# A change to a kernel

A Trainium2 kernel in Tile. Each change is traced through the code before it is run; then its result is given, and at the end why.

## The reference

~~~python
import numpy as np
import jax
import jax.numpy as jnp
def _softmax(x, axis=-1):
    return jax.nn.softmax(x, axis=axis)
def _gelu(x):
    return jax.nn.gelu(x, approximate=True)
def _silu(x):
    return jax.nn.silu(x)
def _sigmoid(x):
    return jax.nn.sigmoid(x)
def _layernorm(x, axis=-1, eps=1e-05):
    m = jnp.mean(x, axis=axis, keepdims=True)
    v = jnp.var(x, axis=axis, keepdims=True)
    return (x - m) / jnp.sqrt(v + eps)
def _scatter_add(tgt, idx, src, axis=0):
    return tgt.at[idx].add(src)
def _segment_sum(src, seg, n):
    return jax.ops.segment_sum(src, seg, n)
kernel_name = 'mk_sandwich_d1_jaxref_r8_67650f'
def setup_inputs(seed: int=0):
    np.random.seed(seed)
    _w = jnp.asarray
    def _L0_attn_setup():
        import jax, jax.numpy as jnp
        import numpy as np
        B, T, C = (4, 512, 256)
        key = jax.random.key(seed)
        k0, k1, k2, k3 = jax.random.split(key, 4)
        s = 0.02
        x = jax.random.normal(k0, (B, T, C), jnp.float32)
        W_act = jax.random.normal(k1, (C, 2 * C), jnp.float32) * s
        W_val = jax.random.normal(k2, (C, C), jnp.float32) * s
        W_rec = jax.random.normal(k3, (C, 2 * C), jnp.float32) * s
        return {'x': x, 'W_act': W_act, 'W_val': W_val, 'W_rec': W_rec}
    _L0_attn_in = _L0_attn_setup()
    def _L0_ffn_setup():
        import jax, jax.numpy as jnp
        import numpy as np
        B, S, H = (2, 64, 256)
        E, I, K = (64, 176, 6)
        NS = 2
        SH_I = I * NS
        key = jax.random.key(seed)
        ks = jax.random.split(key, 6)
        s = 0.02
        return {'hidden_states': jax.random.normal(ks[0], (B, S, H), jnp.float32), 'gate_w': jax.random.normal(ks[1], (E, H), jnp.float32) * s, 'experts_w1': jax.random.normal(ks[2], (E, I, H), jnp.float32) * s, 'experts_w2': jax.random.normal(ks[3], (E, H, I), jnp.float32) * s, 'shared_gate_up': jax.random.normal(ks[4], (2 * SH_I, H), jnp.float32) * s, 'shared_down': jax.random.normal(ks[5], (H, SH_I), jnp.float32) * s}
    _L0_ffn_in = _L0_ffn_setup()
    _d = {'L0_attn_x': _L0_attn_in['x'], 'L0_attn_W_act': _L0_attn_in['W_act'], 'L0_attn_W_val': _L0_attn_in['W_val'], 'L0_attn_W_rec': _L0_attn_in['W_rec'], 'L0_ffn_gate_w': _L0_ffn_in['gate_w'], 'L0_ffn_experts_w1': _L0_ffn_in['experts_w1'], 'L0_ffn_experts_w2': _L0_ffn_in['experts_w2'], 'L0_ffn_shared_gate_up': _L0_ffn_in['shared_gate_up'], 'L0_ffn_shared_down': _L0_ffn_in['shared_down']}
    _x0 = _d['L0_attn_x']
    _d['L0_attn_x'] = jax.random.normal(jax.random.fold_in(jax.random.key(seed), 1), (2, 512, 256), dtype=_x0.dtype)
    del _x0
    return _d
def reference(L0_attn_x, L0_attn_W_act, L0_attn_W_val, L0_attn_W_rec, L0_ffn_gate_w, L0_ffn_experts_w1, L0_ffn_experts_w2, L0_ffn_shared_gate_up, L0_ffn_shared_down):
    def _L0_attn_ref(x, W_act, W_val, W_rec):
        import jax, jax.numpy as jnp
        import numpy as np
        B, T, C = (4, 512, 256)
        Bx, Tx, Cx = x.shape
        shifted = jnp.concatenate([jnp.zeros_like(x[:, :1]), x[:, :-1]], axis=1)
        ct = jnp.concatenate([shifted, x], axis=-1)
        xv = jax.nn.sigmoid(jax.nn.relu(jnp.einsum('btk,ck->btc', ct, W_act)))
        z = xv.reshape(Bx, Tx, Cx // 2, 2)
        re, im = (z[..., 0], z[..., 1])
        mag = jnp.sqrt(re * re + im * im)
        m = jax.lax.cummax(mag, axis=1)
        re, im = (re / m, im / m)
        def cmul(a, b):
            ar, ai = a
            br, bi = b
            return (ar * br - ai * bi, ar * bi + ai * br)
        re_p, im_p = jax.lax.associative_scan(cmul, (re, im), axis=1)
        kv = jnp.stack([re_p, im_p], axis=-1).reshape(Bx, Tx, Cx)
        r = jax.nn.sigmoid(jax.nn.relu(jnp.einsum('btk,ck->btc', ct, W_rec)))
        return jnp.einsum('btk,ck->btc', kv, W_val) * r ** 4
    def _L0_ffn_ref(hidden_states, gate_w, experts_w1, experts_w2, shared_gate_up, shared_down):
        import jax, jax.numpy as jnp
        import numpy as np
        B, S, H = (2, 64, 256)
        E, I, K = (64, 176, 6)
        NS = 2
        SH_I = I * NS
        orig_shape = hidden_states.shape
        x = hidden_states.reshape(-1, orig_shape[-1])
        router_logits = x @ gate_w.T
        probs = jax.nn.softmax(router_logits, axis=-1)
        topk_w, topk_idx = jax.lax.top_k(probs, K)
        topk_w = topk_w / jnp.sum(topk_w, axis=-1, keepdims=True)
        combine = jnp.sum(jax.nn.one_hot(topk_idx, E, dtype=x.dtype) * topk_w[..., None], axis=1)
        h = jax.nn.silu(jnp.einsum('th,eih->tei', x, experts_w1))
        y = jnp.einsum('tei,ehi->teh', h, experts_w2)
        routed_out = jnp.einsum('teh,te->th', y, combine)
        gu = x @ shared_gate_up.T
        g, u = jnp.split(gu, 2, axis=-1)
        shared_out = jax.nn.silu(g) * u @ shared_down.T
        return (routed_out + shared_out).reshape(orig_shape)
    x = L0_attn_x
    x = x + _layernorm(_L0_attn_ref(_layernorm(x, axis=-1), L0_attn_W_act, L0_attn_W_val, L0_attn_W_rec), axis=-1)
    x = x + _layernorm(_L0_ffn_ref(_layernorm(x, axis=-1), L0_ffn_gate_w, L0_ffn_experts_w1, L0_ffn_experts_w2, L0_ffn_shared_gate_up, L0_ffn_shared_down), axis=-1)
    return x
_drawn_inputs = setup_inputs
def setup_inputs(seed=0):
    import zlib
    import numpy as np
    out = dict(_drawn_inputs(seed))
    spreads = {}
    factors = {}
    for name, (base, spread) in spreads.items():
        noise = np.random.default_rng([zlib.crc32(name.encode()), seed]).standard_normal(out[name].shape)
        drawn = base * np.exp(spread * noise) if base else spread * noise
        out[name] = jnp.asarray(drawn.astype(out[name].dtype))
    for name, factor in factors.items():
        out[name] = (out[name] * factor).astype(out[name].dtype)
    return out
~~~

## The kernel

This version passes the check below. Parts that the changes do not touch are left out, as marked.

~~~python
from contextlib import ExitStack
from itertools import cycle
import concourse.bass as bass
import concourse.tile as tile
from concourse import mybir
from concourse.bass import ts
from concourse.masks import make_identity
from concourse._compat import with_exitstack
F32 = mybir.dt.float32
BF16 = mybir.dt.bfloat16
I32 = mybir.dt.int32
U32 = mybir.dt.uint32
AF = mybir.ActivationFunctionType
ALU = mybir.AluOpType
AX = mybir.AxisListType
P = 128
B, T, C = 2, 512, 256
NT = B * T
NTT = NT // P
TPB = T // P
KC = C // P
E, I, TOPK = 64, 176, 6
IB = I - P
SH = 352
EPS = 1e-5
SH_CHUNKS = [(0, 128), (128, 128), (256, 96)]
CAP = NT
NOV = NT * TOPK // P
FLOAT = 1
G = 2
NG = E // G
DEST = C + E
ROW = DEST + E
WROW = 2 * I + C
HALF = P // 2
SEL = 131072.0
MAGIC = 12582912.0
NEG = -3.0e38
GONE = -3.3e38
FAR = 1048576.0
ORDERED = {mybir.EngineType.PE, mybir.EngineType.DVE, mybir.EngineType.Activation, mybir.EngineType.SP}
BEHIND = mybir.DependencyInfo(mybir.DependencyClass.NoSync, mybir.DependencyReason.DATA)
SYNC = mybir.DependencyInfo(mybir.DependencyClass.Sync, mybir.DependencyReason.DATA)
@with_exitstack
def block_kernel(ctx: ExitStack, tc, x, w_act, w_rec, w_val, gate, wa, wb, wb_one, sh_gu, sh_dn, out):
    nc = tc.nc
    const = ctx.enter_context(tc.tile_pool(name="const", bufs=1))
    data = ctx.enter_context(tc.tile_pool(name="data", bufs=1))
    stat = ctx.enter_context(tc.tile_pool(name="stat", bufs=4))
    FIRST, SECOND = 11, 8
    PAIR = G * WROW + C
    wpool = ctx.enter_context(tc.tile_pool(name="wpool", bufs=FIRST))
    arena = data.tile([P, SECOND * PAIR], F32, name="arena")
    carved = 0
    def carve(*shape):
        nonlocal carved
        size = 1
        for d in shape:
            size *= d
        assert carved + size <= SECOND * PAIR
        names = [f"d{i}" for i in range(len(shape))]
        t = arena[:, carved : carved + size].rearrange(
            f"p ({' '.join(names)}) -> p {' '.join(names)}", **dict(zip(names, shape))
        )
        carved += size
        return t
    dram = ctx.enter_context(tc.tile_pool(name="dram", bufs=1, space=bass.MemoryType.DRAM))
    ps = ctx.enter_context(tc.tile_pool(name="ps", bufs=6, space=bass.MemoryType.PSUM))
    mix_stack = ExitStack()
    work = mix_stack.enter_context(tc.tile_pool(name="work", bufs=2))
    mix = mix_stack.enter_context(tc.tile_pool(name="mix", bufs=1))
    x_sb = data.tile([P, NTT, C], F32, name="x_sb")
    w_act_sb = carve(4, C)
    w_rec_sb = carve(4, C)
    r4 = carve(NTT, C)
    for i in range(0, NTT, 2):
        nc.sync.dma_start(
# ... lines 78 to 83 left out
    xnT = mix.tile([P, KC, B, T + 1], F32, name="xnT")
    w_val_sb = const.tile([P, 2, C], F32, name="w_val_sb")
    nc.sync.dma_start(w_val_sb, w_val.rearrange("r p c -> p r c"))
    gate_sb = const.tile([P, KC, E], F32, name="gate_sb")
    nc.sync.dma_start(gate_sb, gate.rearrange("(k p) e -> p k e", p=P))
    sh_gu_sb = const.tile([P, KC, 2 * SH], F32, name="sh_gu_sb")
    sh_dn_sb = carve(len(SH_CHUNKS), C)
    weights = {}
    def load_weights(g):
        n = g % (FIRST + SECOND)
        if n < FIRST:
            w = wpool.tile([P, PAIR], F32, tag="w", name="w_sb")
        else:
            w = arena[:, (n - FIRST) * PAIR : (n - FIRST + 1) * PAIR]
        wa_sb = w[:, : G * WROW].rearrange("p (g r) -> p g r", g=G)
        nc.sync.dma_start(wa_sb, wa[g * G : (g + 1) * G].rearrange("g p r -> p g r"))
        wb_sb = w[:HALF + IB, G * WROW :]
        nc.sync.dma_start(wb_sb, wb[g])
        weights[g] = (wa_sb, wb_sb)
    ident = const.tile([P, P], F32, name="ident")
    make_identity(nc, ident)
    eps_sb = const.tile([P, 1], F32, name="eps_sb")
    nc.gpsimd.memset(eps_sb, EPS)
    upper = const.tile([P, P], BF16, name="upper")
    nc.gpsimd.memset(upper, 1.0)
    nc.gpsimd.affine_select(
        out=upper, in_=upper, compare_op=ALU.is_ge, fill=0.0, base=0, pattern=[[1, P]],
        channel_multiplier=-1,
    )
    ones = const.tile([P, P], BF16, name="ones")
    nc.gpsimd.memset(ones, 1.0)
    big = const.tile([P, P], BF16, name="big")
    nc.gpsimd.memset(big, 0.0)
    nc.gpsimd.affine_select(
        out=big, in_=big, compare_op=ALU.not_equal, fill=SEL, base=0, pattern=[[-1, P]],
        channel_multiplier=1,
    )
    iota_i = carve(P).bitcast(I32)
    nc.gpsimd.iota(iota_i, pattern=[[1, P]], base=0, channel_multiplier=0)
    iota_f = const.tile([P, P], F32, name="iota_f")
    nc.gpsimd.tensor_copy(iota_f, iota_i)
    part_i = const.tile([P, 1], I32, name="part_i")
    nc.gpsimd.iota(part_i, pattern=[[0, 1]], base=0, channel_multiplier=1)
    part_f = const.tile([P, 1], F32, name="part_f")
    nc.gpsimd.tensor_copy(part_f, part_i)
    where = const.tile([P, NTT, 2], BF16, name="where")
    nc.gpsimd.tensor_scalar(where[:, :, 0], iota_f[:, :NTT], 1.0, None, ALU.add)
    nc.gpsimd.tensor_copy(where[:, :, 1], part_f.to_broadcast([P, NTT]))
    ecap = const.tile([P, E], BF16, name="ecap")
    nc.gpsimd.memset(ecap, 0.0)
    nc.gpsimd.tensor_scalar(ecap[0:1, :], iota_f[0:1, :E], float(CAP), None, ALU.mult)
    blank = const.tile([P, ROW], F32, name="blank")
    nc.gpsimd.memset(blank[:, :DEST], 0.0)
    nc.gpsimd.iota(blank[:, DEST:].bitcast(I32), pattern=[[0, E]], base=int(FAR), channel_multiplier=0)
    xs_d = dram.tile([E * CAP, ROW], F32, name="xs_d")
    xs_v = xs_d.rearrange("(e r) c -> r e c", e=E)
    for e in range(0, E, 16):
        nc.sync.dma_start(xs_v[:P, e : e + 16, :], blank.unsqueeze(1).to_broadcast([P, 16, ROW]))
    nc.sync.dma_start(sh_gu_sb, sh_gu.rearrange("(k p) j -> p k j", p=P))
    for j, (o, n) in enumerate(SH_CHUNKS):
        nc.sync.dma_start(sh_dn_sb[:n, j, :], sh_dn[o : o + n, :])
    tok_d = dram.tile([NT, ROW], F32, name="tok_d")
    tok_v = tok_d.rearrange("(i p) c -> p i c", p=P)
    for g in range(FIRST):
        load_weights(g)
    first_i = const.tile([P, NTT], I32, name="first_i")
    for i in range(NTT):
        nc.gpsimd.iota(
            first_i[:, i : i + 1],
            pattern=[[0, 1]],
            base=TOPK * i * P - 1,
            channel_multiplier=TOPK,
        )
    first_f = const.tile([P, NTT], F32, name="first_f")
    nc.gpsimd.tensor_copy(first_f, first_i)
    y_d = dram.tile([NT * TOPK, C], F32, name="y_d")
    y_sh = data.tile([P, NTT, C], F32, name="y_sh")
    order = ExitStack()
    order.enter_context(tc.manual_schedule(engines=ORDERED))
    def inverse_root(var, n, tag):
        r = stat.tile([P, n], F32, tag=tag, name=tag)
        nc.scalar.activation(r, var, AF.Ln, bias=eps_sb)
        nc.scalar.activation(r, r, AF.Exp, scale=-0.5)
        return r
    def logs():
        nc.scalar.preload_act_table_set("natural_log_exp_and_others")
    def measured(src, mv):
        st = stat.tile([P, 6], F32, tag="st", name="st")
        nc.vector.bn_stats(st, src)
        nc.vector.bn_aggr(mv, st)
    H = T // 2
    NPC = NT // H
    TPC = H // P
    nc.gpsimd.memset(xnT[:, :, :, 0:1], 0.0)
    zs = [mix.tile([P, 2, H + 1], F32, name=f"z{c}") for c in range(NPC)]
    mv1s, xns = {}, {}
    def norm_measure(c):
        mv = mv1s[c] = stat.tile([P, TPC, 2], F32, tag="mv", name="mv")
        for j in range(TPC):
            measured(x_sb[:, c * TPC + j, :], mv[:, j, :])
    def norm_apply(c):
        mv = mv1s.pop(c)
        rstd = inverse_root(mv[:, :, 1], TPC, "rstd2")
        xn = xns[c] = work.tile([P, TPC, C], F32, tag="xn", name="xn", bufs=NPC)
        for j in range(TPC):
            nc.vector.tensor_scalar(
                xn[:, j, :], x_sb[:, c * TPC + j, :], mv[:, j, 0:1], rstd[:, j : j + 1],
                ALU.subtract, ALU.mult,
            )
    def to_channels(c):
        b, u = divmod(c, 2)
        xn = xns.pop(c)
        pt = ps.tile([P, KC, H], F32, tag="ps", name="pt")
        for k in range(KC):
            for i in range(TPC):
                nc.tensor.transpose(pt[:, k, ts(i, P)], xn[:, i, ts(k, P)], ident)
        nc.scalar.copy(xnT[:, :, b, 1 + u * H : 1 + (u + 1) * H], pt)
    sqs, cms, rms = {}, {}, {}
    def project_z(c):
        b, u = divmod(c, 2)
        pz = ps.tile([P, 2, H], F32, tag="ps", name="pz")
# ... lines 205 to 215 left out
        sq = sqs[c] = mix.tile([P, 2, H], F32, tag="sq", name="sq", bufs=3)
        nc.scalar.activation(sq, zs[c][:, :, 1 : 1 + H], AF.Square)
    prs = {}
    def project_r(c):
        b, u = divmod(c, 2)
        pr = prs[c] = ps.tile([P, TPC, C], F32, tag="pr", name="pr", bufs=1)
# ... lines 222 to 231 left out
    def gate_sigmoid(c):
        pr = prs.pop(c)
        rr = r4[:, c * TPC : (c + 1) * TPC, :]
        nc.scalar.activation(rr, pr, AF.Sigmoid)
        nc.scalar.activation(rr, rr, AF.Square)
        nc.scalar.activation(rr, rr, AF.Square)
    def gate_logs(c):
        pr = prs.pop(c)
        rr = r4[:, c * TPC : (c + 1) * TPC, :]
        nc.scalar.activation(rr, pr, AF.Relu)
        yield
        nc.scalar.activation(rr, rr, AF.Exp, scale=-1.0)
        yield
        nc.scalar.activation(rr, rr, AF.Ln, bias=1.0)
        yield
        nc.scalar.activation(rr, rr, AF.Exp, scale=-4.0)
        yield
    class Turns:
        def __init__(self):
            self.clock, self.streams, self.last = 0.0, [], None
        def add(self, gen, ready=0.0, place=None, urgent=False):
            place = len(self.streams) if place is None else place
            self.streams.insert(place, [gen, self.clock + ready, None, urgent])
# ... lines 255 to 274 left out
    def spent(n):
        return 0.16 + n / 960
    def largest(c):
        sq = sqs[c]
        nc.vector.tensor_scalar(sq[:, 1, :], sq[:, 1, :], 0.25, None, ALU.max)
        yield spent(H / 2)
        nc.vector.scalar_tensor_tensor(sq[:, 0, :], sq[:, 0, :], 0.25, sq[:, 1, :], ALU.max, ALU.add)
        yield spent(H)
        cm = cms[c] = mix.tile([P, H], F32, tag="cm", name="cm", bufs=3)
        nc.vector.tensor_tensor_scan(
            cm, sq[:, 0, :], sq[:, 0, :], cms[c - 1][:, H - 1 :] if c % 2 else 0.0, ALU.max, ALU.max
        )
        yield spent(2 * H)
    def roots(c):
        sq, cm = sqs[c], cms[c]
        rm = rms[c] = mix.tile([P, H], F32, tag="rm", name="rm", bufs=2)
        nc.scalar.activation(sq[:, 1, :], cm, AF.Ln)
        nc.scalar.activation(rm, sq[:, 1, :], AF.Exp, scale=-0.5)
        nc.scalar.activation(sq[:, 1, :], rm, AF.Square)
    def divide(c):
        sq, cm, rm = sqs.pop(c), cms[c], rms.pop(c)
        nc.vector.scalar_tensor_tensor(sq[:, 0, :], sq[:, 1, :], -0.5, cm, ALU.mult, ALU.mult)
        yield spent(H)
        nc.vector.scalar_tensor_tensor(rm, sq[:, 0, :], 1.5, rm, ALU.add, ALU.mult)
        yield spent(H)
        zc = zs[c][:, :, 1 : 1 + H]
        nc.vector.scalar_tensor_tensor(
            zc, zc, 0.5, rm.unsqueeze(1).to_broadcast([P, 2, H]), ALU.max, ALU.mult
        )
        yield spent(2 * H)
    def times(dst, low):
        shape = list(dst.shape)
        m = mix.tile([P, 2 * H], F32, tag="m", name="m", bufs=2)
# ... lines 308 to 311 left out
        for u in range(2):
            h = m[:, u * H : u * H + 2 * size]
            if len(shape) == 3:
                h = h.rearrange("p (r n) -> p r n", r=2)
            else:
                h = h.rearrange("p (r n h) -> p r n h", r=2, n=shape[2])
            nc.vector.tensor_mul(h, dst, low[:, u : u + 1].to_broadcast(shape))
            halves.append(h)
        yield 2 * spent(2 * size) - 0.08
        nc.vector.tensor_sub(dst[:, 0], halves[0][:, 0], halves[1][:, 1])
        nc.vector.tensor_add(dst[:, 1], halves[0][:, 1], halves[1][:, 0])
        yield 2 * spent(size) - 0.08
    LEVELS = 3
    W = 1 << LEVELS
    def product(c):
        zc = zs[c]
        for k in range(LEVELS):
            h = 1 << k
            v = zc[:, :, 1 : 1 + H].rearrange("p r (n w) -> p r n w", w=2 * h)
            yield from times(v[:, :, :, 2 * h - 1], v[:, :, :, h - 1])
        if c % 2:
            yield from times(zc[:, :, W : W + 1], zc[:, :, 0:1])
        ends = zc[:, :, 1 : 1 + H].rearrange("p r (n w) -> p r n w", w=W)[:, :, :, W - 1]
        for k in range(H.bit_length() - 1 - LEVELS):
            h = 1 << k
            v = ends.rearrange("p r (n w h) -> p r n w h", w=2, h=h)
            yield from times(v[:, :, :, 1, :], v[:, :, :, 0, h - 1 : h])
        if not c % 2:
            nc.scalar.copy(zs[c + 1][:, :, 0:1], zc[:, :, H : H + 1])
        for k in reversed(range(LEVELS)):
            h = 1 << k
            o = 0 if c % 2 else 2 * h
            yield from times(zc[:, :, o + h : 1 + H : 2 * h], zc[:, :, o : 1 + H - h : 2 * h])
    def chain(*parts):
        for part in parts:
            yield from part
    def in_one_go(steps):
        for _ in steps:
            pass
    x2T = mix.tile([P, KC, NT], F32, name="x2T")
    hsh = carve(len(SH_CHUNKS), NT)
    tok = carve(NTT, ROW)
    sel = data.tile([P, NTT, E], BF16, name="sel")
    lg = data.tile([P, NTT, E + 10], F32, name="lg")
    nc.gpsimd.memset(lg[:, :, E : E + 2], NEG)
    none_sel = const.tile([P, E], BF16, name="none_sel")
    nc.gpsimd.memset(none_sel, 0.0)
    rank = data.tile([P, NTT, E], F32, name="rank")
    slot_i = data.tile([P, NTT, TOPK], I32, name="slot_i")
    shift = data.tile([P, NTT], F32, name="shift")
    idle = carve(448)[:1]
    cnt = ps.tile([P, E], F32, tag="cnt", name="cnt", bufs=1)
    scatters = []
    queue = []
    def in_turn(ins):
        if queue:
            tc.add_manual_dep(ins, queue[-1].name, BEHIND, reason="order on GpSimd")
        queue.append(ins)
    def values(t):
        c, j = divmod(t, TPC)
        pv = ps.tile([P, C], F32, tag="ps", name="pv")
        for ri in range(2):
            nc.tensor.matmul(
                pv, zs[c][:, ri, 1 + j * P : 1 + (j + 1) * P], w_val_sb[:, ri, :],
                start=(ri == 0), stop=(ri == 1),
            )
        return pv
    aside = {}
    passed = set()
    def behind(t, step):
        passed.add((t, step))
        for f in aside.pop((t, step), ()):
            f()
    def token_tile(t, pv):
        xt = x_sb[:, t, :]
        y = work.tile([P, C], F32, tag="y", name="y", bufs=4)
        nc.vector.scalar_tensor_tensor(y, r4[:, t, :], 0.0625, pv, ALU.max, ALU.mult)
        yield spent(C)
        mv = stat.tile([P, 2], F32, tag="mv_y", name="mv_y")
        st = stat.tile([P, 6], F32, tag="st", name="st")
        nc.vector.bn_stats(st, y)
        yield spent(C)
        nc.vector.bn_aggr(mv, st)
        rstd = inverse_root(mv[:, 1:2], 1, "rstd_y")
        behind(t, "A")
        yield spent(0)
        yield "wait", 0.9
        nc.vector.scalar_tensor_tensor(xt, y, rstd, xt, ALU.mult, ALU.add)
        yield spent(C)
        mv2 = stat.tile([P, 2], F32, tag="mv_x", name="mv_x")
        st = stat.tile([P, 6], F32, tag="st", name="st")
        nc.vector.bn_stats(st, xt)
        yield spent(C)
# ... lines 405 to 413 left out
        off = stat.tile([P, 1], F32, tag="off_x", name="off_x")
        nc.vector.scalar_tensor_tensor(off, mv2[:, 0:1], -1.0, rstd2, ALU.mult, ALU.mult)
        nc.scalar.activation(tok[:, t, :C], xt, AF.Identity, bias=off, scale=rstd2)
        pt = ps.tile([P, KC, P], F32, tag="ps", name="pt")
        for k in range(KC):
            nc.tensor.transpose(pt[:, k, :], tok[:, t, ts(k, P)], ident)
        yield spent(0)
        yield "wait", 1.2
        nc.scalar.copy(x2T[:, :, ts(t, P)], pt)
        pl = ps.tile([P, E], F32, tag="ps", name="pl")
        for k in range(KC):
            nc.tensor.matmul(
                pl, x2T[:, k, ts(t, P)], gate_sb[:, k, :], start=(k == 0), stop=(k == KC - 1)
            )
        behind(t, "P")
        yield "wait", 0.9
        lt = lg[:, t, :]
        nc.scalar.copy(lt[:, :E], pl)
        behind(t, "Q")
        yield "wait", 0.5
        yield lambda: t == 0 or (t - 1, "D") in passed
        nc.vector.max(lt[:, E + 2 :], lt[:, :E])
        yield spent(E)
        low = stat.tile([P, 1], F32, tag="low", name="low")
        nc.scalar.activation(low, lt[:, E + 2 : E + 3], AF.Copy, scale=-1.0)
        ex = work.tile([P, TOPK], F32, tag="ex", name="ex", bufs=2)
        tsum = stat.tile([P, 1], F32, tag="tsum", name="tsum")
        nc.scalar.activation(ex, lt[:, E + 2 : E + 8], AF.Exp, bias=low, accum_out=tsum)
        comb = tok[:, t, C:DEST]
        nc.scalar.activation(comb, lt[:, :E], AF.Exp, bias=low)
        nc.vector.memset(lt[:, E + 8 :], NEG)
        yield spent(0)
        rest = work.tile([P, E + 2], F32, tag="rest", name="rest", bufs=2)
        nc.vector.match_replace(rest, lt[:, E + 2 :], lt[:, : E + 2], GONE)
        yield spent(2 * E)
        nc.vector.tensor_scalar(sel[:, t, :], rest[:, :E], (NEG + GONE) / 2, None, ALU.is_lt)
        code = ps.tile([P, E], F32, tag="ps", name="code")
        nc.tensor.matmul(code, ones, ecap, start=True, stop=False)
        for j in range(t):
            nc.tensor.matmul(code, ones, sel[:, j, :], start=False, stop=False)
        nc.tensor.matmul(code, upper, sel[:, t, :], start=False, stop=False)
        nc.tensor.matmul(code, big, sel[:, t, :], start=False, stop=True)
        nc.tensor.matmul(cnt, ones, sel[:, t, :], start=(t == 0), stop=(t == NTT - 1))
        behind(t, "D")
        yield spent(E / 2)
        nc.vector.tensor_tensor_scan(
            tok[:, t, DEST:].bitcast(I32), sel[:, t, :], none_sel, first_f[:, t : t + 1], ALU.add, ALU.add
        )
        yield spent(2 * E)
        nc.vector.reciprocal(tsum, tsum)
        nc.scalar.activation(comb, comb, AF.Copy, scale=tsum)
        yield spent(0)
        yield "wait", 0.3
        slot = stat.tile([P, 8], F32, tag="slot", name="slot", bufs=2)
        nc.vector.max(slot, code)
        yield spent(E)
        nc.vector.tensor_scalar(slot_i[:, t, :], slot[:, :TOPK], -(SEL + 1.0), None, ALU.add)
        nc.scalar.copy(rank[:, t, :], code)
        for k in range(TOPK):
            ins = nc.gpsimd.indirect_dma_start(
                out=xs_d[:, :],
                out_offset=bass.IndirectOffsetOnAxis(ap=slot_i[:, t, k : k + 1].bitcast(U32), axis=0),
                in_=tok[:, t, :],
                in_offset=None,
            ).ins
            tc.declare_no_dep(ins, group="scatters", reason="slots are distinct")
            tc.add_to_no_dep_group("scatters", ins)
            scatters.append(ins)
            in_turn(ins)
            if t < NTT - TPC:
                in_turn(nc.gpsimd.memset(idle, 0.0).ins)
        behind(t, "Z")
        yield spent(0)
    ups = mix.tile([P, len(SH_CHUNKS), NT - H], F32, name="ups")
    pgus = {}
    def shared_up(c, j):
        o, n = SH_CHUNKS[j]
        pgu = pgus[c, j] = ps.tile([P, 2, H], F32, tag="ps", name="pgu")
        for u, off in enumerate((o, SH + o)):
            for k in range(KC):
                nc.tensor.matmul(
                    pgu[:n, u, :],
                    sh_gu_sb[:, k, off : off + n],
                    x2T[:, k, ts(c, H)],
                    start=(k == 0),
                    stop=(k == KC - 1),
                )
    def shared_keep(c, j):
        n, pgu = SH_CHUNKS[j][1], pgus.pop((c, j))
        nc.scalar.copy(hsh[:n, j, ts(c, H)], pgu[:n, 0, :])
        nc.scalar.copy(ups[:n, j, ts(c, H)], pgu[:n, 1, :])
    def shared_last(j):
        c, n, pgu = NPC - 1, SH_CHUNKS[j][1], pgus.pop((NPC - 1, j))
        nc.scalar.activation(hsh[:n, j, ts(c, H)], pgu[:n, 0, :], AF.Silu)
        nc.vector.tensor_mul(hsh[:n, j, ts(c, H)], hsh[:n, j, ts(c, H)], pgu[:n, 1, :])
    def shared_silu():
        for j, (o, n) in enumerate(SH_CHUNKS):
            nc.scalar.activation(hsh[:n, j, : NT - H], hsh[:n, j, : NT - H], AF.Silu)
    def shared_mul():
        for j, (o, n) in enumerate(SH_CHUNKS):
            for c in range(NPC - 1):
                nc.vector.tensor_mul(hsh[:n, j, ts(c, H)], hsh[:n, j, ts(c, H)], ups[:n, j, ts(c, H)])
# ... lines 516 to 552 left out
    def maxima():
        for c, ready in ((1, 1.5), (2, 2.0), (3, 25.0)):
            yield "wait", ready
            yield from largest(c)
            if c == 1:
                roots(c)
    def shared_down(c):
        psh = ps.tile([P, TPC, C], F32, tag="ps", name="psh")
        for u in range(TPC):
            for j, (o, n) in enumerate(SH_CHUNKS):
                nc.tensor.matmul(
                    psh[:, u, :],
                    hsh[:n, j, ts(c * TPC + u, P)],
                    sh_dn_sb[:n, j, :],
                    start=(j == 0),
                    stop=(j == len(SH_CHUNKS) - 1),
                )
        nc.scalar.copy(y_sh[:, c * TPC : (c + 1) * TPC, :], psh)
# ... lines 571 to 593 left out
    def first_rows():
        nc.sync.dma_start(tok_v[:, :TPB, :], tok[:, :TPB, :])
    def more_weights():
        for g in (FIRST, FIRST + 1):
            load_weights(g)
# ... lines 599 to 603 left out
    assert not aside
    nc.sync.dma_start(tok_v[:, TPB:, :], tok[:, TPB:, :])
    for j in range(len(SH_CHUNKS)):
        shared_up(NPC - 1, j)
# ... lines 608 to 614 left out
    moe = ctx.enter_context(tc.tile_pool(name="moe", bufs=1))
    hstack = ExitStack()
    hpool = hstack.enter_context(tc.tile_pool(name="hpool", bufs=2))
    cnt_sb = moe.tile([P, E], F32, name="cnt_sb")
    nc.vector.tensor_copy(cnt_sb, cnt)
    ext = moe.tile([P, E], F32, name="ext")
# ... lines 621 to 623 left out
    ovi = moe.tile([P, E], F32, name="ovi")
    nc.vector.tensor_tensor_scan(ovi, ext, ext, 0.0, ALU.add, ALU.max)
    base = moe.tile([P, E], F32, name="base")
    nc.vector.tensor_sub(base, ext, ovi)
    nc.vector.tensor_scalar(base, base, float(P), float(P), ALU.mult, ALU.add)
    total = moe.tile([P, 1], I32, name="total")
    nc.vector.tensor_scalar(total, ovi[:, E - 1 : E], -float(FLOAT), 0.0, ALU.add, ALU.max)
    ovr = moe.tile([P, E], F32, name="ovr")
    nc.vector.tensor_scalar(ovr, ovi, -float(FLOAT), None, ALU.add)
    off = moe.tile([P, E], F32, name="offr")
    nc.vector.tensor_scalar(off, base, float(FLOAT * P), None, ALU.add)
    def further(now, f):
        eid = stat.tile([P, 1], F32, tag="eid", name="eid")
        at = stat.tile([P, E], F32, tag="at", name="at")
        nc.vector.tensor_scalar(at, now, 0.0, None, ALU.is_le, ALU.add, accum_out=eid)
        nc.vector.tensor_scalar(eid, eid, float(E - 1), None, ALU.min)
        one = hpool.tile([P, E], F32, tag="one", name="one")
        nc.vector.tensor_scalar(one, iota_f[:, :E], eid, None, ALU.is_equal)
        ia = stat.tile([P, 1], I32, tag="ia", name="ia")
        nc.vector.scalar_tensor_tensor(ia, eid, float(P), part_f, ALU.mult, ALU.add)
        ib = stat.tile([P, 1], I32, tag="ib", name="ib")
        nc.vector.scalar_tensor_tensor(ib, eid, float(IB), part_f, ALU.mult, ALU.add)
        pick = hpool.tile([P, NTT, E], F32, tag="pick", name="pick", bufs=1)
        start = stat.tile([P, 1], F32, tag="start", name="start")
        nc.vector.tensor_mul(pick[:, 0, :], f, one)
        nc.vector.tensor_reduce(start, pick[:, 0, :], AX.X, ALU.add)
        nc.vector.scalar_tensor_tensor(start, eid, float(CAP), start, ALU.mult, ALU.add)
        nc.vector.tensor_mul(pick, rank, one.unsqueeze(1).to_broadcast([P, NTT, E]))
        at_slot = stat.tile([P, NTT], F32, tag="at_slot", name="at_slot")
        nc.vector.tensor_reduce(at_slot, pick, AX.X, ALU.add)
        nc.vector.tensor_scalar(at_slot, at_slot, start, -(SEL + 1.0), ALU.subtract, ALU.add)
        tab = ps.tile([P, 2], F32, tag="ps", name="tab")
        for i in range(NTT):
            place = hpool.tile([P, P], BF16, tag="place", name="place", bufs=NTT)
            nc.vector.tensor_scalar(place, iota_f, at_slot[:, i : i + 1], None, ALU.is_equal)
            nc.tensor.matmul(tab, place, where[:, i, :], start=(i == 0), stop=(i == NTT - 1))
        yield
        tab_sb = stat.tile([P, 2], F32, tag="tab_sb", name="tab_sb")
        nc.vector.tensor_copy(tab_sb, tab)
        row = stat.tile([P, 1], F32, tag="row", name="row")
        nc.vector.scalar_tensor_tensor(
            row, tab_sb[:, 0:1], float(P), tab_sb[:, 1:2], ALU.mult, ALU.add
        )
        none = stat.tile([P, 1], F32, tag="none", name="none")
        nc.vector.tensor_scalar(none, row, 1.0, FAR, ALU.is_lt, ALU.mult)
        src = stat.tile([P, 1], I32, tag="src", name="src")
        nc.vector.scalar_tensor_tensor(src, row, -float(P), none, ALU.add, ALU.add)
        wa_f = hpool.tile([P, WROW], F32, tag="wa_f", name="wa_f", bufs=1)
        nc.gpsimd.indirect_dma_start(
            out=wa_f,
            out_offset=None,
            in_=wa.rearrange("e p r -> (e p) r"),
            in_offset=bass.IndirectOffsetOnAxis(ap=ia.bitcast(U32), axis=0),
        )
        wb_f = hpool.tile([IB, C], F32, tag="wb_f", name="wb_f", bufs=1)
        nc.gpsimd.indirect_dma_start(
            out=wb_f,
            out_offset=None,
            in_=wb_one.rearrange("e p r -> (e p) r"),
            in_offset=bass.IndirectOffsetOnAxis(ap=ib[:IB].bitcast(U32), axis=0),
        )
        xg = hpool.tile([P, ROW], F32, tag="xg_f", name="xg_f", bufs=1)
        nc.gpsimd.tensor_copy(xg, blank)
        nc.gpsimd.indirect_dma_start(
            out=xg,
            out_offset=None,
            in_=tok_d[:, :],
            in_offset=bass.IndirectOffsetOnAxis(ap=src.bitcast(U32), axis=0),
            bounds_check=NT - 1,
            oob_is_err=False,
        )
        yield
        two = hpool.tile([P, E], F32, tag="two", name="two", bufs=1)
        nc.vector.tensor_mul(two, xg[:, C:DEST], one)
        wt = stat.tile([P, 1], F32, tag="wt", name="wt")
        nc.vector.tensor_reduce(wt, two, AX.X, ALU.add)
        nc.vector.tensor_mul(two, xg[:, DEST:].bitcast(I32), one)
        to = stat.tile([P, 1], F32, tag="to", name="to")
        nc.vector.tensor_reduce(to, two, AX.X, ALU.add)
        to_i = stat.tile([P, 1], I32, tag="to_i", name="to_i")
        nc.vector.tensor_copy(to_i, to)
        yield
        px = ps.tile([P, KC, P], F32, tag="ps", name="px")
        for k in range(KC):
            nc.tensor.transpose(px[:, k, :], xg[:, ts(k, P)], ident)
        xT = hpool.tile([P, KC, P], F32, tag="xT_f", name="xT_f", bufs=1)
        nc.vector.tensor_copy(xT, px)
        yield
        ph = ps.tile([P, I], F32, tag="ps", name="ph")
        for k in range(KC):
            nc.tensor.matmul(ph, xT[:, k, :], wa_f[:, ts(k, I)], start=(k == 0), stop=(k == KC - 1))
        h = hpool.tile([P, I], F32, tag="h_f", name="h_f", bufs=1)
        nc.scalar.activation(h, ph, AF.Silu)
        yield
        pt = ps.tile([P, 2, P], F32, tag="ps", name="pht")
        nc.tensor.transpose(pt[:, 0, :], h[:, :P], ident)
        nc.tensor.transpose(pt[:IB, 1, :], h[:, P:], ident)
        hT = hpool.tile([P, 2, P], F32, tag="hT_f", name="hT_f", bufs=1)
        nc.vector.tensor_copy(hT[:, 0, :], pt[:, 0, :])
        nc.vector.tensor_copy(hT[:IB, 1, :], pt[:IB, 1, :])
        yield
        py = ps.tile([P, C], F32, tag="ps", name="py")
        nc.tensor.matmul(py, hT[:, 0, :], wa_f[:, 2 * I :], start=True, stop=False)
        nc.tensor.matmul(py, hT[:IB, 1, :], wb_f, start=False, stop=True)
        y = hpool.tile([P, C], F32, tag="y_f", name="y_f", bufs=1)
        nc.scalar.activation(y, py, AF.Copy, scale=wt)
        collect(y, to_i)
        yield
    def after_scatters(ins):
        for w in scatters:
            tc.add_manual_dep(ins, w.name, SYNC, reason="reads what every scatter wrote")
    puts = []
    def collect(y, rows):
        ins = nc.gpsimd.indirect_dma_start(
            out=y_d[:, :],
            out_offset=bass.IndirectOffsetOnAxis(ap=rows.bitcast(U32), axis=0),
            in_=y,
            in_offset=None,
            bounds_check=TOPK * NT - 1,
            oob_is_err=False,
        ).ins
        tc.declare_no_dep(ins, group="puts", reason="rows of y_d are disjoint")
        tc.add_to_no_dep_group("puts", ins)
        puts.append(ins)
    def load(g):
        xg = hpool.tile([P, G, ROW], F32, tag="xg", name="xg", bufs=5)
        for q in range(0, G, 1 if g == 0 else G):
            u = 1 if g == 0 else G
            after_scatters(nc.sync.dma_start(xg[:, q : q + u, :], xs_v[:P, g * G + q : g * G + q + u, :]).ins)
        return xg
    def turn(xg, g):
        px = ps.tile([P, G, KC, P], F32, tag="pr", name="px", bufs=1)
        for q in range(G):
            for k in range(KC):
                nc.tensor.transpose(px[:, q, k, :], xg[:, q, ts(k, P)], ident)
        cols = hpool.tile([P, 2, G], F32, tag="cols", name="cols", bufs=12)
        flat = xg.rearrange("p q r -> p (q r)")
        for u, o in enumerate((C + g * G, DEST + g * G)):
            nc.vector.tensor_copy(cols[:, u, :].bitcast(I32), flat[:, o : o + ROW + 2 : ROW + 1].bitcast(I32))
        xT = hpool.tile([P, G, KC, P], F32, tag="xT", name="xT")
        nc.vector.tensor_copy(xT, px)
        return xT, cols
    h_tiles = [hpool.tile([P, (G + 1) * P], F32, tag=f"h{i}", name="h", bufs=1) for i in range(2)]
    for t in h_tiles:
        nc.gpsimd.memset(t[:, G * P :], 0.0)
    h_turns = cycle(h_tiles)
    def up(xT, w1s):
        ph = ps.tile([P, G, I], F32, tag="ps", name="ph")
        for q, w1 in enumerate(w1s):
            for k in range(KC):
                nc.tensor.matmul(
                    ph[:, q, :], xT[:, q, k, :], w1[:, ts(k, I)], start=(k == 0), stop=(k == KC - 1)
                )
        h = next(h_turns)
        nc.scalar.activation(h[:, : G * P].rearrange("p (q c) -> p q c", q=G), ph[:, :, :P], AF.Silu)
        nc.scalar.activation(
            h[:, G * P :].rearrange("p (q c) -> p q c", q=G)[:, :, :IB], ph[:, :, P:], AF.Silu
        )
        return h
    def turn_h(h):
        pt = ps.tile([P, G + 1, P], F32, tag="ps", name="pht")
        for q in range(G):
            nc.tensor.transpose(pt[:, q, :], h[:, ts(q, P)], ident)
        nc.tensor.transpose(pt[: HALF + IB, G, :], h[:, G * P : G * P + HALF + IB], ident)
        hT = hpool.tile([P, G + 1, P], F32, tag="hT", name="hT")
        nc.vector.tensor_copy(hT[:, :G, :], pt[:, :G, :])
        nc.vector.tensor_copy(hT[: HALF + IB, G, :], pt[: HALF + IB, G, :])
        return hT
    def down(hT, w2as, w2b, wts, rows):
        pys = []
        for q in range(G):
            py = ps.tile([P, C], F32, tag="ps", name="py")
            nc.tensor.matmul(py, hT[:, q, :], w2as[q], start=True, stop=False)
            pys.append(py)
        for q in range(G):
            lo = q * HALF
            nc.tensor.matmul(pys[q], hT[lo : lo + IB, G, :], w2b[lo : lo + IB, :], start=False, stop=True)
        y = hpool.tile([P, G, C], F32, tag="y", name="y", bufs=6)
        for q in range(G):
            nc.scalar.activation(y[:, q, :], pys[q], AF.Copy, scale=wts[q])
            collect(y[:, q, :], rows[q])
    floats = []
    for f in range(FLOAT):
        now, at = ovi, base
        if f:
            now = moe.tile([P, E], F32, tag="now", name="now")
            nc.vector.tensor_scalar(now, ovi, -float(f), None, ALU.add)
            at = moe.tile([P, E], F32, tag="off", name="off")
            nc.vector.tensor_scalar(at, base, float(f * P), None, ALU.add)
        floats.append(further(now, at))
        next(floats[f])
    def float_step(n):
        f, step = divmod(n - 3, 6)
        if 0 <= f < FLOAT:
            next(floats[f])
    def keep_warm(n):
        warm = ps.tile([P, C], F32, tag="ps", name="warm")
        for i in range(n):
            nc.tensor.matmul(warm, ident, x_sb[:, 0, :], start=(i == 0), stop=(i == n - 1))
    keep_warm(18)
    AHEAD = 4
    xgs, xTs, hs, hTs, cols = {}, {}, {}, {}, {}
    for g in range(AHEAD):
        xgs[g] = load(g)
    loaded = FIRST + SECOND
    for n in range(NG + 2):
        if n + AHEAD < NG:
            xgs[n + AHEAD] = load(n + AHEAD)
        if FIRST + 2 + n < FIRST + SECOND:
            load_weights(FIRST + 2 + n)
        if 0 <= n - 2 < NG:
            hTs[n - 2] = turn_h(hs.pop(n - 2))
        if n < NG:
            xTs[n], cols[n] = turn(xgs.pop(n), n)
        float_step(n)
        if 0 <= n - 1 < NG:
            wa_sb, wb_sb = weights[n - 1]
            hs[n - 1] = up(xTs.pop(n - 1), [wa_sb[:, q, : 2 * I] for q in range(G)])
        if 0 <= n - 2 < NG:
            m = n - 2
            wa_sb, wb_sb = weights[m]
            col = cols.pop(m)
            down(
                hTs.pop(m),
                [wa_sb[:, q, 2 * I :] for q in range(G)],
                wb_sb,
                [col[:, 0, q : q + 1] for q in range(G)],
                [col[:, 1, q : q + 1] for q in range(G)],
            )
            if m < NTT:
                nc.scalar.activation(x_sb[:, m, :], x_sb[:, m, :], AF.Identity, bias=shift[:, m : m + 1])
            if loaded < NG:
                load_weights(loaded)
                loaded += 1
    count = stat.tile([P, 1], I32, tag="count", name="count")
    keep_warm(14)
    nc.scalar.copy(count, total)
    left = nc.values_load(count[0:1, 0:1], min_val=0, max_val=NOV)
    with tc.For_i(0, left, 1):
        in_one_go(further(ovr, off))
        nc.vector.tensor_scalar(ovr, ovr, -1.0, None, ALU.add)
        nc.vector.tensor_scalar(off, off, float(P), None, ALU.add)
    hstack.close()
    tpool = ctx.enter_context(tc.tile_pool(name="tpool", bufs=3))
    y_v = y_d.rearrange("(i p k) c -> p i k c", k=TOPK, p=P)
    half = TOPK // 2
    yks, pos, mvs, rstds = {}, {}, {}, {}
    for i in range(NTT):
        yks[i] = tpool.tile([P, TOPK, C], F32, tag="yk", name="yk", bufs=NTT)
        for eng, o in ((nc.sync, 0), (nc.scalar if i < 4 else nc.sync, half)):
            ins = eng.dma_start(yks[i][:, o : o + half, :], y_v[:, i, o : o + half]).ins
            for w in puts:
                tc.add_manual_dep(ins, w.name, SYNC, reason="reads what every block wrote")
    nc.scalar.preload_act_table_set("sqrt_and_others")
    keep_warm(6)
    def total_up(i):
        yk = yks.pop(i)
        po = pos[i] = ps.tile([P, C], F32, tag="ps", name="po")
        nc.tensor.matmul(po, ident, y_sh[:, i, :], start=True, stop=False)
        pieces = [(0, half)] if i < NTT - 2 else [(k, k + 1) for k in range(half)]
        for o, u in pieces:
            nc.vector.tensor_add(yk[:, o:u, :], yk[:, o:u, :], yk[:, half + o : half + u, :])
        for k in range(half):
            nc.tensor.matmul(po, ident, yk[:, k, :], start=False, stop=(k == half - 1))
    def measure(i):
        mv = mvs[i] = stat.tile([P, 2], F32, tag="mv_o", name="mv_o")
        st = stat.tile([P, 6], F32, tag="st", name="st")
        nc.vector.bn_stats(st, pos[i])
        nc.vector.bn_aggr(mv, st)
        rstd = rstds[i] = stat.tile([P, 1], F32, tag="rstd_o", name="rstd_o")
        nc.scalar.activation(rstd, mv[:, 1:2], AF.Sqrt, bias=eps_sb)
    def put_out(i):
        po, mv, rstd = pos.pop(i), mvs.pop(i), rstds.pop(i)
        nc.vector.reciprocal(rstd, rstd)
        o_sb = tpool.tile([P, C], F32, tag="o_sb", name="o_sb", bufs=4)
        if i < NTT - 2:
            shift = stat.tile([P, 1], F32, tag="shift", name="shift")
            nc.vector.scalar_tensor_tensor(shift, mv[:, 0:1], -1.0, rstd, ALU.mult, ALU.mult)
            nc.scalar.activation(o_sb, po, AF.Identity, bias=shift, scale=rstd)
            nc.gpsimd.tensor_add(o_sb, o_sb, x_sb[:, i, :])
        else:
            nc.vector.tensor_scalar(o_sb, po, mv[:, 0:1], rstd, ALU.subtract, ALU.mult)
            nc.vector.tensor_add(o_sb, o_sb, x_sb[:, i, :])
        b, t0 = i // TPB, (i % TPB) * P
        nc.sync.dma_start(out[b, t0 : t0 + P, :], o_sb)
    for i in range(NTT + 1):
        if i < NTT:
# ... lines 911 to 917 left out
def kernel(**inputs):
# ... lines 919 to 940 left out
    args = [
        nc.dram_tensor(k, v.shape, mybir.dt.from_np(v.dtype), kind="ExternalInput").ap()
        for k, v in arrays.items()
    ]
    args.append(nc.dram_tensor("out", (B, T, C), F32, kind="ExternalOutput").ap())
# ... lines 946 to 950 left out
~~~

## The check

Each version is built for the chip and then run in the instruction-level simulator with its race detector on. The run must end, and the outputs must be finite and agree with the reference within bounds. A version can fail by a data race, a semaphore race, a deadlock, NaN or inf, wrong values, a read of memory that it has not written, or a refusal by the build. The simulator fills memory that was never written with NaN and refuses most reads of bytes that still belong to an earlier tile. Tile gives a tile its slot at its first write; tiles of one tag take their slots in the order in which the code first writes them, while other ready work may be reordered; a deadlock over slots is found when the kernel is built.

## Change 1, to the kernel above

~~~diff
--- before.py
+++ after.py
@@ -10,6 +10,7 @@
 BF16 = mybir.dt.bfloat16
 I32 = mybir.dt.int32
 U32 = mybir.dt.uint32
+U8 = mybir.dt.uint8
 AF = mybir.ActivationFunctionType
 ALU = mybir.AluOpType
 AX = mybir.AxisListType
@@ -30,7 +31,8 @@
 G = 2
 NG = E // G
 DEST = C + E
-ROW = DEST + E
+COUNTS = DEST + 1
+ROW = COUNTS + E // 4
 WROW = 2 * I + C
 HALF = P // 2
 SEL = 131072.0
@@ -133,8 +135,10 @@
     nc.gpsimd.memset(ecap, 0.0)
     nc.gpsimd.tensor_scalar(ecap[0:1, :], iota_f[0:1, :E], float(CAP), None, ALU.mult)
     blank = const.tile([P, ROW], F32, name="blank")
-    nc.gpsimd.memset(blank[:, :DEST], 0.0)
-    nc.gpsimd.iota(blank[:, DEST:].bitcast(I32), pattern=[[0, E]], base=int(FAR), channel_multiplier=0)
+    nc.gpsimd.memset(blank, 0.0)
+    nc.gpsimd.iota(
+        blank[:, DEST:COUNTS].bitcast(I32), pattern=[[0, 1]], base=int(FAR), channel_multiplier=0
+    )
     xs_d = dram.tile([E * CAP, ROW], F32, name="xs_d")
     xs_v = xs_d.rearrange("(e r) c -> r e c", e=E)
     for e in range(0, E, 16):
@@ -146,17 +150,7 @@
     tok_v = tok_d.rearrange("(i p) c -> p i c", p=P)
     for g in range(FIRST):
         load_weights(g)
-    first_i = const.tile([P, NTT], I32, name="first_i")
-    for i in range(NTT):
-        nc.gpsimd.iota(
-            first_i[:, i : i + 1],
-            pattern=[[0, 1]],
-            base=TOPK * i * P - 1,
-            channel_multiplier=TOPK,
-        )
-    first_f = const.tile([P, NTT], F32, name="first_f")
-    nc.gpsimd.tensor_copy(first_f, first_i)
-    y_d = dram.tile([NT * TOPK, C], F32, name="y_d")
+    y_d = dram.tile([NT * TOPK + 1, C], F32, name="y_d")
     y_sh = data.tile([P, NTT, C], F32, name="y_sh")
     order = ExitStack()
     order.enter_context(tc.manual_schedule(engines=ORDERED))
@@ -351,6 +345,10 @@
     x2T = mix.tile([P, KC, NT], F32, name="x2T")
     hsh = carve(len(SH_CHUNKS), NT)
     tok = carve(NTT, ROW)
+    nc.gpsimd.iota(
+        tok[:, :, DEST:COUNTS].bitcast(I32), pattern=[[TOPK * P, NTT], [0, 1]], base=0,
+        channel_multiplier=TOPK,
+    )
     sel = data.tile([P, NTT, E], BF16, name="sel")
     lg = data.tile([P, NTT, E + 10], F32, name="lg")
     nc.gpsimd.memset(lg[:, :, E : E + 2], NEG)
@@ -359,7 +357,7 @@
     rank = data.tile([P, NTT, E], F32, name="rank")
     slot_i = data.tile([P, NTT, TOPK], I32, name="slot_i")
     shift = data.tile([P, NTT], F32, name="shift")
-    idle = carve(448)[:1]
+    idle = carve(224)[:1]
     cnt = ps.tile([P, E], F32, tag="cnt", name="cnt", bufs=1)
     scatters = []
     queue = []
@@ -457,7 +455,7 @@
         behind(t, "D")
         yield spent(E / 2)
         nc.vector.tensor_tensor_scan(
-            tok[:, t, DEST:].bitcast(I32), sel[:, t, :], none_sel, first_f[:, t : t + 1], ALU.add, ALU.add
+            tok[:, t, COUNTS:].bitcast(U8), sel[:, t, :], none_sel, 0.0, ALU.add, ALU.add
         )
         yield spent(2 * E)
         nc.vector.reciprocal(tsum, tsum)
@@ -697,11 +695,11 @@
         nc.vector.tensor_mul(two, xg[:, C:DEST], one)
         wt = stat.tile([P, 1], F32, tag="wt", name="wt")
         nc.vector.tensor_reduce(wt, two, AX.X, ALU.add)
-        nc.vector.tensor_mul(two, xg[:, DEST:].bitcast(I32), one)
+        nc.vector.tensor_mul(two, xg[:, COUNTS:].bitcast(U8), one)
         to = stat.tile([P, 1], F32, tag="to", name="to")
         nc.vector.tensor_reduce(to, two, AX.X, ALU.add)
         to_i = stat.tile([P, 1], I32, tag="to_i", name="to_i")
-        nc.vector.tensor_copy(to_i, to)
+        nc.vector.tensor_add(to_i, to, xg[:, DEST:COUNTS].bitcast(I32))
         yield
         px = ps.tile([P, KC, P], F32, tag="ps", name="px")
         for k in range(KC):
@@ -739,7 +737,7 @@
             out_offset=bass.IndirectOffsetOnAxis(ap=rows.bitcast(U32), axis=0),
             in_=y,
             in_offset=None,
-            bounds_check=TOPK * NT - 1,
+            bounds_check=TOPK * NT,
             oob_is_err=False,
         ).ins
         tc.declare_no_dep(ins, group="puts", reason="rows of y_d are disjoint")
@@ -758,8 +756,11 @@
                 nc.tensor.transpose(px[:, q, k, :], xg[:, q, ts(k, P)], ident)
         cols = hpool.tile([P, 2, G], F32, tag="cols", name="cols", bufs=12)
         flat = xg.rearrange("p q r -> p (q r)")
-        for u, o in enumerate((C + g * G, DEST + g * G)):
-            nc.vector.tensor_copy(cols[:, u, :].bitcast(I32), flat[:, o : o + ROW + 2 : ROW + 1].bitcast(I32))
+        o = C + g * G
+        nc.vector.tensor_copy(cols[:, 0, :], flat[:, o : o + ROW + 2 : ROW + 1])
+        o = 4 * COUNTS + g * G
+        counts = flat.bitcast(U8)[:, o : o + 4 * ROW + 2 : 4 * ROW + 1]
+        nc.vector.tensor_add(cols[:, 1, :].bitcast(I32), counts, xg[:, :, DEST].bitcast(I32))
         xT = hpool.tile([P, G, KC, P], F32, tag="xT", name="xT")
         nc.vector.tensor_copy(xT, px)
         return xT, cols
@@ -865,7 +866,7 @@
         nc.vector.tensor_scalar(off, off, float(P), None, ALU.add)
     hstack.close()
     tpool = ctx.enter_context(tc.tile_pool(name="tpool", bufs=3))
-    y_v = y_d.rearrange("(i p k) c -> p i k c", k=TOPK, p=P)
+    y_v = y_d[1:, :].rearrange("(i p k) c -> p i k c", k=TOPK, p=P)
     half = TOPK // 2
     yks, pos, mvs, rstds = {}, {}, {}, {}
     for i in range(NTT):
~~~

### Trace

1. The hunks, in the diff's order.
- `U8 = mybir.dt.uint8` adds a name.
- `COUNTS = DEST + 1`, `ROW = COUNTS + E // 4`. C=256 and E=64 give DEST=320, COUNTS=321, ROW=337 (was 384). This touches `blank`, `xs_d`, `tok_d`, `tok` and both `xg` tags.
- `blank`: memset over the whole row, then an iota on column 320 only.
- `first_i` and `first_f` are removed. `y_d` grows to 6145 rows.
- A new GpSimd iota writes `tok[:, :, DEST:COUNTS]`.
- `idle` shrinks from 448 to 224 floats.
- The scan writes 64 bytes at `tok[:, t, COUNTS:]` from initial 0.0.
- `further` reads the bytes and adds column 320 into `to_i`.
- `collect`: `bounds_check` becomes 6144.
- `turn`: the one two-trip loop becomes a copy plus an add.
- `y_v` views `y_d[1:, :]`.

2. Does the arithmetic of the destination row survive? Before, the scan began at 6·token−1, so the k-th chosen expert (k=1..6) got 6·token+k−1. Now the iota gives 768·i+6·p = 6·token and the scan gives k, so the sum is 6·token+k. That is one higher, and `y_v = y_d[1:, :]` removes the one. First token: rows 1..6 of `y_d`. Middle, token 512: 3073..3078, read as 3072..3077 of the view. Last, token 1023: 6138+6 = 6144, the last of 6145 rows. The view has 6144 rows, so `(i p k)` = 8·128·6 divides exactly. Row 0 is neither written nor read.

3. Are unused slots still dropped, and is row 6144 kept? A blank row carries the integer 1048576 in column 320 and bytes of 0, so the sum is 1048576, above 6144. With the limit `TOPK * NT` the real maximum passes; the old limit 6143 would have dropped it. The view is `y_d[:, :]` with no offset, so the index counts from row 0, which is what the +1 assumes. The Vector engine computes in fp32, exact below 2^24 as the Trainium skill says of VectorE; 1048576 and 6144 are both inside.

4. Is every byte of a row written before it is read? In `tok`, columns 0..255 come from the Identity activation, 256..319 from `comb`, 320 from the new iota, and 321..336 from the scan, whose `bitcast(U8)` of 16 floats gives 64 elements, matching `sel[:, t, :]` and `none_sel`. 320+1+16 = 337, no gap. In `blank`, the memset covers all 337 columns and the iota rewrites one. Both are GpSimd instructions on the same partitions, and Tile orders overlapping writes.

5. Who owns the bytes of `tok` when the iota runs? The carving goes 1024, 1024, 2048 (4096), 768 (4864), 128 (4992), `hsh` 3072 (8064), then `tok` 8·337 = 2696 (10760), then `idle` 224 (10984). The limit is 8·1472 = 11776, so the assert holds. The bytes 8064..10760 have no earlier tenant. Later tenants are weight blocks 16, 17 and 18 (arena slots 5, 6, 7, from 7360), loaded at n=3, 4, 5 of the last loop. Before, `tok` ended at 11136, also in slot 7, so the same loads wait for `tok`. These are writes after tracked reads on one tile. Block 18 also covers `idle`, as it did.

6. Is the scatter ordered behind the new iota? The scatter reads `tok[:, t, :]` including column 320. `declare_no_dep` names only the group "scatters", to which the iota does not belong, so the dependence on it stays. The same holds for the two Sync DMAs into `tok_v`. The iota waits on nothing produced later, so it closes no cycle; GpSimd is not in `ORDERED`.

7. Is the iota's shape right? The output `tok[:, :, 320:321]` is [128, 8, 1] with a step of 337, and the pattern `[[768, 8], [0, 1]]` has 8 and 1 with channel multiplier 6. The last value is 5376+762 = 6138, which fits.

8. Are the narrow operands legal? The scan writes uint8 at byte 4·321 of the row, in SBUF; the skill's SBUF page lets a one-byte dtype start anywhere, and the rule about narrow writes concerns PSUM. Counts reach 6, so no byte overflows. A scan that accumulates into a one-byte output might meet a builder check; the printed lines show an int32 output of the same call passing, and nothing printed shows a check on uint8. This stays a small residual.

9. Does `turn` pick the right bytes? For g=0 the weight elements are 256 and 256+338 = 594 = 337+257. The counts start at 1284 with step 1349: 1284 and 2633 = 1348+1285, expert 1 in block 1. For g=16: 1316 and 2665 = 1348+1317. For g=31: 1346 and 2695 = 1348+1347, with stop 2696, the exact length of the row in bytes (4·674). The slice spans 1350 bytes with step 1349, two elements. `xg[:, :, DEST]` is [128, 2], equal to `counts` and to `cols[:, 1, :]`. All three begin at partition 0, so no quadrants differ. `flat` is dense, so the bitcast to bytes is well formed; the same-width bitcast of a stepped view was used before as well.

10. Does `further` agree? `xg[:, COUNTS:].bitcast(U8)` is [128, 64] against `one`, into fp32 `two`; the reduction picks the one count. `to` plus column 320 goes to int32 `to_i`. For a skipped gather row, `xg` keeps the copy of `blank`: 0 + 1048576, dropped. The copy moves integer bits as fp32 on GpSimd, as `blank` did before with the same value 0x00100000; zero bytes add no new pattern. Rows with packed counts such as 0x06060606 travel by DMA only, and are no NaN pattern.

11. Do stale names remain? In the printed lines `first_f` had one reader, the scan, now changed. The omitted part of `token_tile` lies before that scan and cannot be checked. `C:DEST` in `comb` and `two` still means the 64 weights.

12. Does the shorter `idle` matter? It is only a spacer; no line reads it. Its memsets are chained by `in_turn` to scatters, whose order stays. Readers of `xs_d` wait through `after_scatters`, so pace decides nothing.

13. Weighing: indices, bounds, coverage and lifetimes close. The riskiest new access is the strided byte read at g=31, closed by `o + 4 * ROW + 2` = 2696, exactly the row's end; the uint8 scan output is the remaining doubt, as a build refusal. The forecast is that this version passes.

Verdict before the run: it passes the check (chance of passing: 87 in 100).

### Result

The version passed the check. It also gave the right result on a Trainium2 chip.

## Why change 1 passed

A near version produced NaN or inf:

~~~text
NonfiniteError: arena_67 has 1 nan elements, 0.0023182492581602376%
~~~

From that version to this one:

~~~diff
--- before.py
+++ after.py
@@ -151,5 +151,5 @@
     for g in range(FIRST):
         load_weights(g)
-    y_d = dram.tile([NT * TOPK, C], F32, name="y_d")
+    y_d = dram.tile([NT * TOPK + 1, C], F32, name="y_d")
     y_sh = data.tile([P, NTT, C], F32, name="y_sh")
     order = ExitStack()
@@ -347,5 +347,5 @@
     tok = carve(NTT, ROW)
     nc.gpsimd.iota(
-        tok[:, :, DEST:COUNTS].bitcast(I32), pattern=[[TOPK * P, NTT], [0, 1]], base=-1,
+        tok[:, :, DEST:COUNTS].bitcast(I32), pattern=[[TOPK * P, NTT], [0, 1]], base=0,
         channel_multiplier=TOPK,
     )
@@ -738,5 +738,5 @@
             in_=y,
             in_offset=None,
-            bounds_check=TOPK * NT - 1,
+            bounds_check=TOPK * NT,
             oob_is_err=False,
         ).ins
@@ -867,5 +867,5 @@
     hstack.close()
     tpool = ctx.enter_context(tc.tile_pool(name="tpool", bufs=3))
-    y_v = y_d.rearrange("(i p k) c -> p i k c", k=TOPK, p=P)
+    y_v = y_d[1:, :].rearrange("(i p k) c -> p i k c", k=TOPK, p=P)
     half = TOPK // 2
     yks, pos, mvs, rstds = {}, {}, {}, {}
~~~

The delicate place is the integer stored in column 320 of each `tok` row, a fp32 buffer. The near version filled it with `base=-1`, so row 0 (tile 0, partition 0; 768·0+6·0−1) held −1, whose bits 0xFFFFFFFF are a NaN when read as fp32. The message fits exactly: 1 NaN, and 0.0023182…% is 1 in 43136 = 128·337, the size of `tok[:, t, :]`. That is the scatter's `in_=tok[:, t, :]`, so the reader is likely the scatter of tile 0; the message names only `arena_67`.

With `base=0` the column holds 0 to 6138, none of them NaN bits. The missing −1 is made good by one spare row in `y_d`, `bounds_check=TOPK * NT` and `y_d[1:, :]`: rows 1 to 6144 written, read as 0 to 6143 of the view.

The rule, that a finite check reads these bytes as fp32, comes from the message. The DMAs move the column under the fp32 type, while the printed compute instructions that read a token's value from it go through `bitcast(I32)`, so harm on a chip is unlikely; no chip run of the near version is shown.

The older kernel also used `base=TOPK * i * P - 1`, but kept it as an integer and then as −1.0 in `first_f`. Its scan would still write −1 for token 0 before its first chosen expert; no printed line excludes that, so expert 0 being chosen is a likely protection, not a shown one.

The trace in hindsight. The forecast was right. Steps 2 and 3 decided it: the shift by one is consistent across iota, `y_d`, limit and view. No step's conclusion is false, but the "last loop" of step 5 is the loop `for n in range(NG + 2)`, which `tc.For_i` and the output loops follow. The recount agrees: 337 columns, arena 10984 of 11776, byte stop 2696, last row 6144.

The trace did miss why the shift exists. Step 2 treats it as arithmetic; step 10 tests NaN bits for the packed counts and names the bits of `blank`'s column 320, but never looks at the bits of that column in `tok`, and step 13 ranks the strided byte read as riskiest. Step 7 gives the iota's largest value, not the smallest.

The doubt left in step 8, a uint8 scan output, is settled: it builds and gave the right result on the chip. Step 11 rests partly on left-out lines of `token_tile`.

To carry over. When integers are stored in a buffer typed fp32 and moved under that type, check the bit pattern of the smallest and largest value: −1 is a NaN to the checker. If a base is shifted to avoid it, follow the shift through buffer size, bounds limit and read view.
